# A change to a kernel

A Trainium2 kernel in raw Bass. Each change is traced through the code before it is run; then its result is given, and at the end why.

## The inputs

The reference program's inputs, by name, type and shape:

~~~text
x: float32 [6250, 128]
src: int32 [100000]
dst: int32 [100000]
edge_attr_64: float32 [100000, 64]
edge_weight: float32 [100000]
L1_gnn_ln_g: float32 [128]
L1_gnn_ln_b: float32 [128]
L1_gnn_W_l: float32 [128, 128]
L1_gnn_b_l: float32 [128]
L1_gnn_W_r: float32 [128, 128]
L1_gnn_b_r: float32 [128]
L1_gnn_att: float32 [8, 16]
L1_gnn_bias: float32 [128]
L2_gnn_W1: float32 [320, 128]
L2_gnn_b1: float32 [128]
L2_gnn_W2: float32 [128, 128]
L2_gnn_b2: float32 [128]
L2_gnn_Wn: float32 [128, 128]
L2_gnn_bn: float32 [128]
L2_gnn_gamma: float32 [128]
L2_gnn_beta: float32 [128]
L3_gnn_w_self: float32 [128, 128]
L3_gnn_b_self: float32 [128]
L3_gnn_w_neigh: float32 [128, 128]
L3_gnn_b_neigh: float32 [128]
L3_gnn_w_id: float32 [128, 128]
L3_gnn_b_id: float32 [128]
L3_gnn_a_low: float32 [128, 1]
L3_gnn_ab_low: float32 [1]
L3_gnn_a_high: float32 [128, 1]
L3_gnn_ab_high: float32 [1]
L3_gnn_a_id: float32 [128, 1]
L3_gnn_ab_id: float32 [1]
~~~

## The kernel

This version passes the check below. Parts that the changes do not touch are left out, as marked.

~~~python
from contextlib import ExitStack
import concourse.bass as bass
from concourse import mybir
F32 = mybir.dt.float32
I32 = mybir.dt.int32
U32 = mybir.dt.uint32
BF16 = mybir.dt.bfloat16
ALU = mybir.AluOpType
ACT = mybir.ActivationFunctionType
AX_X = mybir.AxisListType.X
NODES, EDGES, D, REL, HEADS = 6250, 100000, 128, 64, 8
P = 128
HC = D // HEADS
TQ = 4
NIT = 14
QB = 14
NQ = NIT * QB
NT = NQ * TQ
EPAD = NT * P
CH = 7
TP = NT // CH
NB = -(-NODES // P)
NPAD = NB * P
BT = 7
NBAT = NB // BT
QE = TQ * P
UNDER_WAY = 42
RING = 7
FILLS = RING
ONEHOT_RING = {0: 7, 1: 2, 2: 2, 3: 7}
# ... lines 31 to 38 stand in the diff
EPS = 1e-5
LRANK, SLOT, WEIGHT, FIRST = range(4)
HI, LO = range(2)
# ... lines 42 to 48 stand in the diff
                w_self, b_self, w_neigh, b_neigh, w_id, b_id,
                a_low, ab_low, a_high, ab_high, a_id, ab_id, out):
    with ExitStack() as ctx:
        def sb(name, shape, dt=F32):
            return ctx.enter_context(nc.sbuf_tensor(name, shape, dt))
        def sem(name):
# ... lines 55 to 57 left out
        part_d = dram("partial", (PROWS, ROWW))
        xl_d, a_d, x3_d = (dram(n, (NPAD, D)) for n in ("xl", "a_src", "x3"))
        xr_d, b_d = (dram(n, (XROWS + NPAD, D)) for n in ("xr_by_rank", "b_by_rank"))
        lrank_d = dram("local_rank", (NT, P), BF16)
        pen_d = dram("scan_penalties", (NT * HEADS, 2 * P))
        rank0_d = dram("first_rank", (NT, 1), I32)
        nlr_d, rdeg_d = dram("node_local_rank", (NB, P), BF16), dram("reciprocal_degree", (NB, P))
        ident = sb("ident", [P, P])
        iota_row = sb("iota_row", [P, P])
# ... lines 67 to 73 left out
        rec = sb("rec", [P, NT, 4])
        hilo = sb("hilo", [P, NT, 2], BF16)
        srct = sb("srct", [P, NT + RING * TQ], I32)
        tail_i = sb("tail_i", [TP, CH], I32)
        head_i = sb("head_i", [TP, CH], I32)
        node_row = sb("node_row", [P, NB + BT], I32)
        node_xr = sb("node_xr", [P, NB], I32)
        rank0, offs = sb("rank0", [1, NT], I32), sb("offs", [1, NT], I32)
        block_rank = sb("block_rank", [1, NB], I32)
# ... lines 83 to 96 left out
        xa = sb("xa", [P, NB, D])
        srcq = sb("srcq", [P, RING * TQ], I32)
        g = sb("g", [P, RING * TQ, D])
        work = sb("work", [P, 3 * RING * QE])
        win = work[:, 0:RING * QE].rearrange("p (r f) -> p r f", f=D)
        rel = work[:, RING * QE:2 * RING * QE].rearrange("p (s e) -> p s e", e=QE)
        lrb = work[:, 2 * RING * QE:2 * RING * QE + RING * QE // 2].bitcast(BF16).rearrange(
            "p (s e) -> p s e", e=QE)
        pen = work[0:TQ * HEADS, 2 * RING * QE + RING * QE // 2:3 * RING * QE].rearrange(
# ... lines 106 to 113 stand in the diff
        hist_b = work[:, 0:3 * CH * P].bitcast(BF16)
        wins = g[:, 0:2 * BT, :].rearrange("p (s r) f -> p s r f", r=BT)
        nodes_ph = quads[:].rearrange("p r e -> p (r e)")
        sel = nodes_ph[:, 0:2 * BT * P].rearrange("p (s r n) -> p s r n", s=2, n=P)
        rows = nodes_ph[:, 2 * BT * P:4 * BT * P].rearrange("p (s r f) -> p s r f", s=2, f=D)
        rows_2 = nodes_ph[:, 2 * BT * P:4 * BT * P].rearrange("p (r f) -> p r f", f=2 * D)
        hi1 = hist_b[:, 0:RING * TQ * NB].rearrange("p (r t e) -> p r t e", t=TQ, e=NB)
        lo1 = hist_b[:, RING * TQ * NB:RING * TQ * (NB + P)].rearrange("p (r t e) -> p r t e", t=TQ, e=P)
        alpha_s = sb("alpha_s", [P, 2, TQ * HEADS])
# ... lines 123 to 129 stand in the diff
        lrow_i, lrow = acc[0:TP, 0:NT].bitcast(I32), acc[0:TP, NT:2 * NT]
        penc = acc[0:HEADS, 2 * NT:4 * NT].rearrange("p (k t) -> p k t", k=2)
        agg = acc[:, 4 * NT:4 * NT + BT * ROWW].rearrange("p (b f) -> p b f", f=ROWW)
        part_s = acc[:, 4 * NT + BT * ROWW:4 * NT + (BT + 2 * TQ) * ROWW].rearrange("p (r t f) -> p r t f", r=2, f=ROWW)
        cmax = work[0:HEADS, 0:3 * NT].rearrange("p (k t) -> p k t", k=3)
        cexp = sb("cexp", [TP, 4, CH, HEADS])
# ... lines 136 to 140 left out
        tails = agg[0:TP]
        heads = out7[0:TP].rearrange("p b f -> p (b f)")[:, 0:CH * ROWW].rearrange("p (c f) -> p c f", f=ROWW)
        own = work[:, 0:NB * D].rearrange("p (j f) -> p j f", f=D)
        mix = work[:, NB * D:NB * D + BT * 2 * D].rearrange("p (b f) -> p b f", f=2 * D)
        mix_a = work[:, NB * D + BT * 2 * D:NB * D + 2 * BT * 2 * D].rearrange("p (b f) -> p b f", f=2 * D)
# ... lines 146 to 153 left out
        hist = sb("hist", [NB, 8, P])
        histi = sb("histi", [NB, 2, P], I32)
        nlr_s = sb("nlr_s", [NB, P], BF16)
        htot = sb("htot", [NB, 2])
# ... lines 158 to 165 left out
        def nview(buf, parts=P, dt=F32):
            v = buf[0:parts].rearrange("p b f -> p (b f)")
            return v if dt == F32 else v.bitcast(dt)
        dst_ei, wcol = nview(y7, dt=I32)[:, 0:NT], nview(x7)[:, 0:NT]
        hilo_i = nview(out7, dt=I32)[:, 0:2 * NT].rearrange("p (k t) -> p k t", k=2)
        lrank_b = nview(nt7, TP, BF16)[:, 0:CH * P].rearrange("p (c e) -> p c e", e=P)
        tsm = sb("tsm", [TP, 12, CH])
        rank0_s = sb("rank0_s", [TP, CH], I32)
        tail0_i = sb("tail0_i", [TP, 2, CH], I32)
        xr0_i = sb("xr0_i", [NB, P], I32)
# ... lines 176 to 182 stand in the diff
        consts_made, zeros_made, zeroed = sem("consts_made"), sem("zeros_made"), sem("zeroed")
        prep_pe, prep_dve, rows_ready, rows_saved, rank0_in = (
            sem(n) for n in ("prep_pe", "prep_dve", "rows_ready", "rows_saved", "rank0_in"))
        pool_step, offs_ready = sem("pool_step"), sem("offs_ready")
        tables_kept, lrow_in = sem("tables_kept"), sem("lrow_in")
# ... lines 188 to 192 left out
        partial_done, partial_copied = sem("partial_done"), sem("partial_copied")
        partial_stored = [sem(f"partial_stored{r}") for r in range(2)]
        onehot_ready = sem("onehot_ready")
# ... lines 196 to 199 left out
        slope_ready, leaky_ready, alpha_done, alpha_copied, alpha_t_done, scan_done, max_t_done = (
            sem(n) for n in ("slope_ready", "leaky_ready", "alpha_done", "alpha_copied", "alpha_t_done",
                             "scan_done", "max_t_done"))
        shift_ready, ex_ready, weighted = (sem(n) for n in ("shift_ready", "ex_ready", "weighted"))
        hidden_ready, hidden_used, messages_ready = (sem(n) for n in ("hidden_ready", "hidden_used", "messages_ready"))
        tails_in, last_tails_in, heads_in, chain_pe, chain_dve, chain_act, chain_out = (
            sem(n) for n in ("tails_in", "last_tails_in", "heads_in", "chain_pe", "chain_dve", "chain_act", "chain_out"))
# ... lines 207 to 218 left out
        def uses(n, q, ring):
            return (QB // ring) * n + q // ring
        def sweep(eng, stages, span=1, beside=None):
# ... lines 222 to 227 left out
            with eng.Fori(0, turns - 1) as m:
                for q in range(span * QB):
# ... lines 230 to 233 left out
            for q in range(span * QB):
                for stage, lead in stages:
                    if q + lead < span * QB:
# ... lines 237 to 242 left out
        assert NIT // 2 == NBAT and STEP_TABLES + COUNT_LEAD >= 2 * QB and STEP_TABLES + 4 < 2 * QB
        def is_batch(b, batch):
            return isinstance(b, int) and b == batch
        def states(b):
            if isinstance(b, int):
                return xa[:, b * BT:(b + 1) * BT, :]
            return xa[:, bass.ds(b * BT, BT), :]
        def loaded_values(engine, table, first, count, top):
            _, values = nc.values_load_multi_w_load_instructions(
                table[0:1, bass.ds(first, count)], engines=[engine], min_val=0, max_val=top,
                skip_runtime_bounds_check_because="a rank is at most the number of nodes")
# ... lines 254 to 263 left out
        def _(sp):
# ... lines 265 to 283 left out
            assert len(loads) == N_WEIGHTS
            for to, of in loads:
                sp.dma_start(to, of).then_inc(weights_in, 16)
# ... lines 287 to 291 left out
            sp.dma_start(rank0[:], rank0_d.rearrange("t o -> o t")).then_inc(rank0_in, 16)
            sp.wait_ge(rank0_in, 16)
            sp.wait_ge(partial_done, FILLS + UNDER_WAY)
            for k, of in ((0, loc), (1, lastf)):
                for c in range(CH):
                    sp.dma_start(pen_d[c * TP * HEADS:(c + 1) * TP * HEADS, k * P:(k + 1) * P].rearrange(
# ... lines 298 to 304 stand in the diff
                             zeros[:, 0:D].unsqueeze(1).broadcast_to([P, XROWS // P, D])).then_inc(zeroed, 16)
            sp.wait_ge(rows_saved, 16 * (2 + 2 * CH))
            sp.wait_ge(hist_dve, 3)
            sp.dma_start(nlr_d, nlr_s[:]).then_inc(tables_kept, 16)
            sp.dma_start(rdeg_d, hist[:, 7, :]).then_inc(tables_kept, 16)
            sp.wait_ge(tables_kept, 16 * 2)
            def load_blocks(at):
                b, layer = at % NBAT, (0, 2, 3)[at // NBAT]
                first = loaded_values(mybir.EngineType.SP, block_rank, b * BT, BT, NPAD)
                if b == 0:
                    sp.wait_ge(partial_copied, FILLS + (layer + 1) * NQ)
# ... lines 316 to 318 left out
                for r in range(BT):
                    sp.dma_start(wins[:, at % 2, r, :], acc[:, bass.ds(first[r], P)]).then_inc(block_in[at % 2], 16)
# ... lines 321 to 324 left out
            def store_node_rows(to, layer):
                with sp.Fori(0, NBAT) as b:
                    sp.wait_ge(node_out, NBAT * layer + b + 2)
                    sp.dma_start(to[bass.ds(b * (BT * P), BT * P), :].rearrange("(j k) f -> k j f", k=P),
                                 out7[:, :, 0:D]).then_inc(rows_stored, 16)
            def load_windows(l, by_rank):
                def stage(n, q):
                    i, s = n * QB + q, q % RING
                    sp.wait_ge(expanded[l], i + 1)
                    _, first = nc.values_load_multi_w_load_instructions(
                        rank0[0:1, bass.ds(i * TQ, TQ)], engines=[mybir.EngineType.SP], min_val=0, max_val=NPAD,
                        skip_runtime_bounds_check_because="a rank is below the number of nodes")
                    for t in range(TQ):
                        sp.dma_start(win[:, s * TQ + t, :], by_rank[bass.ds(first[t], P), :]).then_inc(loaded[l][s], 16)
# ... lines 339 to 341 left out
            sp.wait_ge(rank_scattered, 16 * NB)
            sweep(sp, [(load_windows(1, xr_d), 0)])
            store_node_rows(a_d, 1)
            sp.wait_ge(rank_scattered, 32 * NB)
# ... lines 346 to 360 left out
            for r in range(2):
                sp.wait_ge(partial_stored[r], 16 + 16 * NQ // 2)
        @block.gpsimd
        def _(pool):
            pool.memset(ones[:], 1.0)
            pool.memset(ones_b[:], 1.0)
            pool.memset(bias_parts[:], 0.0)
            pool.memset(ident[:], 0.0)
            pool.memset(tri[:], 1.0)
            pool.memset(trieq[:], 1.0)
# ... lines 371 to 378 stand in the diff
                               pattern=[[1, P]], channel_multiplier=-1)
            pool.affine_select(out=tri[:], in_=tri[:], compare_op=ALU.is_gt, fill=0.0, base=0,
                               pattern=[[1, P]], channel_multiplier=-1)
            pool.affine_select(out=trieq[:], in_=trieq[:], compare_op=ALU.is_ge, fill=0.0, base=0,
                               pattern=[[1, P]], channel_multiplier=-1)
            pool.affine_select(out=hmask[:], in_=hmask[:], compare_op=ALU.is_ge, fill=0.0, base=0,
                               pattern=[[-HC, HEADS]], channel_multiplier=1)
            pool.drain()
            pool.affine_select(out=hmask[:], in_=hmask[:], compare_op=ALU.is_ge, fill=0.0, base=HC - 1,
                               pattern=[[HC, HEADS]], channel_multiplier=-1)
            pool.drain()
            pool.sem_inc(consts_made, 1)
            def gather_quads(l, table):
                with pool.Fori(0, NIT) as n:
                    for q in range(QB):
                        s = q % RING
                        pool.wait_ge(src_idx_ready, NQ * l + n * QB + q + 1)
                        pool.sem_inc(pool_step, 1)
                        for t in range(TQ):
                            pool.indirect_dma_start(
                                g[:, s * TQ + t, :], None, table,
# ... lines 400 to 418 stand in the diff
                                            heads[:, c, :], None).then_inc(chain_out, 16)
                pool.wait_ge(chain_out, 16 * CH)
            def node_rows_in(b):
                pool.wait_ge(node_idx_ready, b + 1)
                pool.sem_inc(pool_step, 1)
                for r in range(BT):
                    pool.indirect_dma_start(agg[:, r, :], None, part_d,
                                            bass.IndirectOffsetOnAxis(nidx[:, r:r + 1].bitcast(U32), 0)
                                            ).then_inc(node_rows, 16)
            def rank_rows_out(l, to, b):
                pool.wait_ge(node_out, NBAT * l + b + 2)
                pool.sem_inc(pool_step, 1)
                for r in range(BT):
                    pool.indirect_dma_start(to, bass.IndirectOffsetOnAxis(xidx[:, r:r + 1].bitcast(U32), 0),
                                            out7[:, r, D:2 * D], None).then_inc(rank_scattered, 16)
            def select(layer, b):
# ... lines 435 to 437 left out
                if layer == 2:
                    if b == 0:
                        pool.wait_ge(partial_done, FILLS + 3 * NQ)
                    pool.tensor_scalar(sel[:, at % 2].rearrange("p r n -> p (r n)"), nlr[:, at % 2, :], iota_col[:, 0:1],
                                       None, ALU.is_equal).then_inc(sel_ready, 1)
                else:
                    if b == 0:
                        pool.wait_ge(partial_done, FILLS + 4 * NQ)
                    pool.wait_ge(rdr_in, 16 * (b + 1))
                    to = sel[:, at % 2].rearrange("p r n -> p (r n)")
                    pool.tensor_scalar(to, nlr[:, at % 2, :], iota_col[:, 0:1], None, ALU.is_equal)
# ... lines 449 to 475 left out
        def _(pe):
# ... lines 477 to 502 left out
            mm(bank[3][0:NB, 0:P], zeros[:, 0:NB], zeros[:, 0:P])
            def sum_partials(n, q):
                i = n * QB + q
                at = NQ + i
                pe.wait_ge(onehot_ready, at + 1)
                pe.wait_ge(weighted, i + 3)
                pe.wait_ge(partial_copied, FILLS + at)
                for t in range(TQ):
                    last = mm(part_ps(t), onehot[:, q % ONEHOT_RING[1], t, :], msg[:, q % 2, t, :])
                last.then_inc(partial_done, 1)
            def sum_ranks(l, rows_of, rows_ready):
                def stage(n, q):
                    i, r = n * QB + q, q % ONEHOT_RING[l]
                    at, to = NQ * l + i, partial_bank(l, q)
                    off = loaded_values(mybir.EngineType.PE, offs, i * TQ, TQ, QE - P)
                    pe.wait_ge(partial_copied, FILLS + at + 1 - len(PARTIAL_BANKS[l]))
                    mm(to[:, :], zeros[0:1, 0:P // 2].bitcast(BF16), ones_b[0:1, :].unsqueeze(1).broadcast_to([1, TQ, P]),
                       stop=False)
                    pe.wait_ge(onehot_ready, at + 1)
                    if rows_ready is None:
                        pe.wait_ge(gathered[q % RING], 16 * TQ * ((NQ // RING) * l + uses(n, q, RING) + 1))
                    else:
                        pe.wait_ge(rows_ready, i + 3)
                    for t in range(TQ):
                        last = mm(to[:, bass.ds(off[t], P)], rows_of(q, t), onehot[:, r, t, :], start=False, stop=t == TQ - 1)
# ... lines 528 to 531 left out
            def count(n, q):
                i, r = n * QB + q, q % RING
                pe.wait_ge(hist_ready, i + 1)
                for t in range(TQ):
                    last = mm(bank[3][0:NB, 0:P], hi1[:, r, t, :], lo1[:, r, t, :], start=False, stop=False)
                last.then_inc(hist_done, 1)
            def tails_ready(c):
                if c == 0:
                    pe.wait_ge(tails_in, 16 * (CH - 1))
                if c == CH - 1:
                    pe.wait_ge(last_tails_in, 16)
            def chain_sums():
                w, per = D + HEADS, 3
                for c2 in range(CH):
                    to = bank[c2 // per][0:TP, (c2 % per) * w:(c2 % per + 1) * w]
                    for c in range(c2 + 1):
                        last = mm(to, chain_m[:, c2 * (c2 + 1) // 2 + c, :], tails[:, c, 0:w],
                                  start=(c == 0), stop=(c == c2))
                last.then_inc(chain_pe, 1)
            def to_columns(src, w, base):
                for r in range(BT):
                    last = flip(bank[base + r // 4][:, (r % 4) * P:(r % 4 + 1) * P], src[:, r, 0:w])
                return last
            def project(done, base, w_cat, bias_row):
                for r in range(BT):
                    to = bank[base + r // 2][:, (r % 2) * 2 * D:(r % 2 + 1) * 2 * D]
# ... lines 558 to 574 left out
            def tables_on_pe(m, q):
# ... lines 576 to 580 left out
                if q == STEP_TABLES + 1:
                    pe.wait_ge(hist_dve, 1)
                    mm(bank[2][0:NB, 0:2], tri[0:NB, 0:NB], htot[:]).then_inc(hist_pe, 1)
                if q == STEP_TABLES + 3:
                    pe.wait_ge(hist_dve, 2)
                    flip(bank[2][0:1, P + 2 * NB:P + 3 * NB], htot[:, 1:2])
                    for k in range(2):
                        last = flip(bank[2][:, P + k * NB:P + (k + 1) * NB], hist[:, 5 + k, :])
# ... lines 589 to 592 left out
            pe.wait_ge(partial_copied, FILLS + NQ)
# ... lines 594 to 618 left out
            def expand_gat(n, q):
                i, r, s = n * QB + q, q % 2, q % RING
                pe.wait_ge(gathered[s], 16 * TQ * (NQ // RING + uses(n, q, RING) + 1))
# ... lines 622 to 629 left out
            def scores(n, q):
                i, r = n * QB + q, q % 2
# ... lines 632 to 636 left out
            def scores_t(n, q):
                i, r = n * QB + q, q % 2
# ... lines 639 to 641 left out
            def maxima_t(n, q):
                i, r = n * QB + q, q % 2
# ... lines 644 to 649 left out
            for c in range(CH):
                tails_ready(c)
                last = flip(bank[c // 4][0:HEADS, (c % 4) * TP:(c % 4 + 1) * TP],
                            tails[:, c, D + HEADS:ROWW])
# ... lines 654 to 667 left out
            def expand_mlp(n, q):
                i, r, s = n * QB + q, q % 2, q % RING
                pe.wait_ge(loaded[2][s], 16 * (TQ + 2) * (uses(n, q, RING) + 1))
                pe.wait_ge(onehot_t_ready[2], i + 1)
                pe.wait_ge(gathered[s], 16 * TQ * (2 * NQ // RING + uses(n, q, RING) + 1))
# ... lines 673 to 679 left out
            def second_layer(n, q):
                i, r = n * QB + q, q % 2
# ... lines 682 to 686 left out
            sweep(pe, [(second_layer, 1), (expand_mlp, 2),
                       (sum_ranks(2, lambda q, t: msg[:, q % 2, t, 0:D], messages_ready), 1)])
            pe.wait_ge(partial_copied, FILLS + 3 * NQ)
# ... lines 690 to 718 left out
            pe.wait_ge(partial_copied, FILLS + 4 * NQ)
# ... lines 720 to 727 left out
            for b in range(NBAT):
# ... lines 729 to 732 left out
                for r in range(BT):
                    to = bank[4 + r // 2][:, (r % 2) * 2 * D:(r % 2 + 1) * 2 * D]
                    mm(to, sel[:, at % 2, r, :], rows_2[:, r, :], stop=False)
                    mm(to, ident[:], own[:, b * BT + r:b * BT + r + 1, :].broadcast_to([P, 2, D]), start=False, stop=False)
# ... lines 737 to 741 left out
        def _(act):
            act.sem_inc(partial_copied, FILLS)
            act.sem_inc(alpha_copied, 2)
            act.sem_inc(ex_ready, 2)
# ... lines 746 to 752 left out
            for s in partial_stored + [rows_stored, state_stored, out_stored]:
# ... lines 754 to 758 left out
            def put_partials(n, q):
                i, r = n * QB + q, q % 2
                at = NQ + i
                act.wait_ge(partial_done, FILLS + at + 1)
                act.wait_ge(partial_stored[r], 16 * (uses(n, q, 2) + 1))
                for h in range(2):
                    last = nc.scalar.copy(part_s[:, r, 2 * h:2 * h + 2, :],
# ... lines 766 to 772 stand in the diff
                    i, s = n * QB + q, q % RING
                    act.wait_ge(used, i + 1 + ahead)
                    nc.scalar.copy(srcq[:, s * TQ:(s + 1) * TQ],
                                   srct[:, bass.ds(i * TQ + RING * TQ, TQ)]).then_inc(src_idx_ready, 1)
                return stage
            def load_columns(l):
                def stage(n, q):
                    i, s = n * QB + q, q % RING
# ... lines 781 to 783 left out
                    act.dma_start(lrb[:, s, :], bcast(lrank_d[bass.ds(i * TQ, TQ), :].rearrange("t e -> (t e)"), P)
                                  ).then_inc(loaded[l][s], 16)
                    if l == 1:
                        act.dma_start(pen[:, s, :, :].rearrange("p k e -> p (k e)"),
                                      pen_d[bass.ds(i * TQ * HEADS, TQ * HEADS), :]).then_inc(loaded[l][s], 16)
                    else:
                        act.dma_start(rel[0:REL, s, :], rel_t[:, bass.ds(i * QE, QE)]).then_inc(loaded[l][s], 16)
# ... lines 791 to 794 left out
            def columns_out(done):
                act.wait_ge(xt_done, done + 2)
                act.wait_ge(z_done, done + 1)
                nc.scalar.copy(ht7[:, 0:4, :], bank[0][:, :].rearrange("p (r n) -> p r n", n=P))
                return nc.scalar.copy(ht7[:, 4:BT, :], bank[1][:, 0:3 * P].rearrange("p (r n) -> p r n", n=P))
            def rows_out(done, base, b):
                act.wait_ge(z_done, done + 2)
                act.wait_ge(rows_stored, 16 + 16 * done)
                if not is_batch(done, 0):
                    act.wait_ge(rank_scattered, 16 * BT * done)
                for k in range(4):
                    c = 2 if k < 3 else 1
                    nc.scalar.copy(out7[:, 2 * k:2 * k + c, :],
                                   bank[base + k][:, 0:c * 2 * D].rearrange("p (r f) -> p r f", f=2 * D))
                nc.scalar.copy(xidx[:], node_xr[:, bass.ds(b * BT, BT)]).then_inc(node_out, 1)
# ... lines 810 to 816 left out
            def apply_norm(of, to, k, count, done, free=None):
# ... lines 818 to 820 left out
                for r in range(BT):
                    last = nc.scalar.activation(to[:, r, :], of[:, r, :], ACT.Identity, bias=nshift[:, k, r:r + 1],
                                                scale=rstd[:, k, r:r + 1])
                last.then_inc(done, 1)
# ... lines 825 to 845 left out
            def slopes(n, q):
                i, r = n * QB + q, q % 2
# ... lines 848 to 850 left out
            def copy_scores(n, q):
                i, r = n * QB + q, q % 2
                act.wait_ge(alpha_done, i + 3)
                act.wait_ge(shift_ready, i + 1)
                nc.scalar.copy(alpha_s[:, r, :], bank[2][:, 0:TQ * HEADS]).then_inc(alpha_copied, 1)
            def exponentials(n, q):
# ... lines 857 to 863 stand in the diff
            nc.scalar.activation(cexp[:, 0], cexp[:, 0], ACT.Exp)
            nc.scalar.activation(cexp[:, 1], cexp[:, 1], ACT.Exp)
            nc.scalar.activation(cexp[:, 2], cexp[:, 2], ACT.Exp).then_inc(chain_act, 1)
            def step(b):
                root(NBAT + b + 1)
                rows_out(NBAT + b, 2, b)
# ... lines 870 to 876 left out
            def hidden(n, q):
                i, r = n * QB + q, q % 2
# ... lines 879 to 908 left out
            def gate(z, k, count):
# ... lines 910 to 912 left out
                else:
                    nc.scalar.activation(z[:, 2, :], z[:, 1, :], ACT.Exp, scale=(1.0, -1.0)[k - 1]).then_inc(exp_ready, 1)
            def split(b, k, c):
                z = bank[OWN_BANKS[k % 2]][:, 0:c * 2 * D].rearrange("p (r f) -> p r f", f=2 * D)
                nc.scalar.copy(own[:, bass.ds(b * BT + 2 * k, c), :], z[:, :, 0:D])
# ... lines 918 to 936 left out
            sweep(act, [(refill(partial_done, 3 * NQ + FILLS), 0)], 2, own_columns)
# ... lines 938 to 981 left out
        def _(dve):
# ... lines 983 to 990 left out
            v.tensor_copy(iota_row[:], iota_i[:])
# ... lines 992 to 996 left out
            v.tensor_copy(tsm[:, 8, :], tail0_i[:, 0, :])
            v.tensor_copy(tsm[:, 9, :], tail0_i[:, 1, :])
# ... lines 999 to 1028 left out
            v.tensor_tensor(slotf, lrank, tsm[:, 4, :].unsqueeze(2).broadcast_to([TP, CH, P]), ALU.add)
# ... lines 1030 to 1043 left out
            v.tensor_copy(tail_i[:], tsm[:, 5, :])
            v.scalar_tensor_tensor(out=tsm[:, 6, :], in0=tsm[:, 5, :], scalar=float(P), in1=tsm[:, 9, :],
# ... lines 1046 to 1049 left out
            v.tensor_tensor(head_i[:], tsm[:, 6, :], tsm[:, 9, :], ALU.add)
            dve.wait_ge(prep_pe, 2)
            for field, k in ((SLOT, 0), (FIRST, 2), (LRANK, 4)):
                v.tensor_copy(rec[:, 0:4 * TP, field], bank[k][:, 0:4 * TP])
                v.tensor_copy(rec[:, 4 * TP:NT, field], bank[k + 1][:, 0:3 * TP])
            v.tensor_copy(rec[:, :, WEIGHT], wcol)
            v.tensor_copy(iota_ps, iota_row[:])
# ... lines 1057 to 1060 left out
            v.tensor_tensor(offs[:].rearrange("o (q t) -> o q t", t=TQ), rank0[:].rearrange("o (q t) -> o q t", t=TQ),
                            rank0[:].rearrange("o (q t) -> o q t", t=TQ)[:, :, 0:1].broadcast_to([1, NQ, TQ]),
                            ALU.subtract).then_inc(offs_ready, 1)
            def of_tiles(table, width, i, field):
                return table[:, bass.ds(i * TQ, TQ), field].unsqueeze(2).broadcast_to([P, TQ, width])
            def every_tile(width, i, field, table=rec):
                return (iota_ps[:, 0:width].unsqueeze(1).broadcast_to([P, TQ, width]), of_tiles(table, width, i, field))
            def accumulate(l):
                def stage(n, q):
                    i = n * QB + q
                    first = loaded_values(mybir.EngineType.DVE, rank0, i * TQ, 1, NPAD)[0]
                    window = acc[:, bass.ds(first, QE)]
                    dve.drain()
                    dve.wait_ge(partial_done, FILLS + NQ * l + i + 1)
                    v.tensor_tensor(window, partial_bank(l, q)[:, :], window, ALU.add).then_inc(partial_copied, 1)
                return stage
            def equal_slots(l):
                def stage(n, q):
                    i, to = n * QB + q, q % ONEHOT_RING[l]
                    dve.wait_ge(partial_done, FILLS + NQ * l + i + 1 - ONEHOT_RING[l])
                    v.tensor_tensor(onehot[:, to], *every_tile(P, i, LRANK), ALU.is_equal).then_inc(onehot_ready, 1)
                return stage
            def weighted_ranks(n, q):
                i, to = n * QB + q, q % ONEHOT_RING[0]
                dve.wait_ge(partial_done, FILLS + i + 1 - ONEHOT_RING[0])
                v.tensor_tensor(onehot[:, to], *every_tile(P, i, LRANK), ALU.is_equal)
# ... lines 1087 to 1100 stand in the diff
                v.tensor_tensor(hi1[:, to], *every_tile(NB, i, HI, hilo), ALU.is_equal)
                v.tensor_tensor(lo1[:, to], *every_tile(P, i, LO, hilo), ALU.is_equal).then_inc(hist_ready, 1)
            def transposed_one_hots(l, per_quad):
                def stage(n, q):
                    i, r, s = n * QB + q, q % 2, q % RING
                    dve.wait_ge(loaded[l][s], 16 * per_quad * (uses(n, q, RING) + 1))
                    dve.wait_ge(expanded[l], i + 1 + RING - 2)
                    v.tensor_scalar(onehot_t[:, r, :], lrb[:, s, :], iota_col[:, 0:1], None,
                                    ALU.is_equal).then_inc(onehot_t_ready[l], 1)
                return stage
            def norm_stats(of, k=0):
                for r in range(BT):
                    v.bn_stats(bst[:, r, :], of[:, r, :])
# ... lines 1114 to 1135 left out
            def layer_norm(to, of, count):
                norm_stats(of)
                norm_scale(count)
                for r in range(BT):
                    v.tensor_scalar(to[:, r, :], of[:, r, :], mv[:, 0, r, 0:1], rstd[:, 0, r:r + 1], ALU.subtract, ALU.mult)
                dve.drain()
            def next_indices(b):
                v.tensor_copy(nidx[:], node_row[:, bass.ds(b * BT + BT, BT)]).then_inc(node_idx_ready, 1)
            def bc7(v2):
                return v2.unsqueeze(1).broadcast_to([P, BT, D])
            def tables(m, q):
                if not is_batch(m, NIT // 2 - 1):
                    return
                if q == STEP_WEIGHTS:
                    dve.wait_ge(weights_in, 16 * N_WEIGHTS)
                    v.tensor_copy(lnb3[:], lnb[:, 0:1].broadcast_to([P, 3])).then_inc(prep_dve, 1)
                high, rest, middle = (nview(buf, 3)[:, 0:5 * D] for buf in (x7, h7, y7))
# ... lines 1153 to 1161 left out
                for k, part, of in ((0, high, biases[:]), (1, middle, rest)):
                    if q == STEP_WEIGHTS + 4 + 2 * k:
                        v.tensor_copy(bias_parts[0:3], of)
# ... lines 1165 to 1167 left out
                        v.tensor_tensor(rest, of, part, ALU.subtract)
# ... lines 1169 to 1178 left out
                if q == STEP_TABLES:
                    dve.wait_ge(hist_done, RING + NQ)
                    v.tensor_copy(hist[:, 0, :], bank[3][0:NB, 0:P])
                    dve.drain()
                    v.tensor_scalar(hist[:, 1, :], hist[:, 0, :], 0.0, None, ALU.is_gt)
                    dve.drain()
                    v.tensor_reduce(htot[:, 0:1], hist[:, 0, :], AX_X, ALU.add)
                    v.tensor_reduce(htot[:, 1:2], hist[:, 1, :], AX_X, ALU.add)
                    v.tensor_tensor_scan(hist[:, 2, :], hist[:, 0, :], zeros[0:NB, 0:P], 0.0, ALU.add, ALU.max)
                    v.tensor_tensor_scan(hist[:, 3, :], hist[:, 1, :], zeros[0:NB, 0:P], 0.0, ALU.add, ALU.max)
                    v.tensor_copy(hist[:, 4, :], xr0_i[:])
                    dve.drain()
                    dve.sem_inc(hist_dve, 1)
                if q == STEP_TABLES + 2:
                    dve.wait_ge(hist_pe, 1)
                    v.tensor_copy(htot[:], bank[2][0:NB, 0:2])
                    v.scalar_tensor_tensor(out=hist[:, 6, :], in0=hist[:, 3, :], scalar=-1.0 - NO_RANK, in1=hist[:, 1, :],
                                           op0=ALU.add, op1=ALU.mult)
                    dve.drain()
                    v.tensor_scalar(nlr_s[:], hist[:, 6, :], NO_RANK, None, ALU.add)
                    v.tensor_scalar(hist[:, 2, :], hist[:, 2, :], htot[:, 0:1], -1.0, ALU.add, ALU.add)
                    v.scalar_tensor_tensor(out=hist[:, 3, :], in0=hist[:, 3, :], scalar=htot[:, 1:2], in1=hist[:, 1, :],
                                           op0=ALU.add, op1=ALU.subtract)
                    dve.drain()
                    v.tensor_copy(histi[:, 0, :], hist[:, 2, :])
                    v.tensor_copy(histi[:, 1, :], hist[:, 3, :])
                    dve.drain()
                    v.tensor_scalar(histi[:, 0, :], histi[:, 0, :], 7, 7, ALU.arith_shift_right, ALU.logical_shift_left)
                    v.tensor_scalar(histi[:, 1, :], histi[:, 1, :], P - 1, None, ALU.bitwise_and)
                    dve.drain()
                    v.tensor_copy(hist[:, 5, :], histi[:, 0, :])
                    v.tensor_copy(hist[:, 2, :], histi[:, 1, :])
# ... lines 1211 to 1217 stand in the diff
                    dve.drain()
                    v.tensor_tensor(hist[:, 5, :], hist[:, 5, :], hist[:, 1, :], ALU.mult)
                    v.tensor_tensor(hist[:, 6, :], hist[:, 6, :], hist[:, 4, :], ALU.add)
                    dve.drain()
                    v.tensor_scalar(hist[:, 5, :], hist[:, 5, :], float(ZROW), None, ALU.add)
                    dve.drain()
                    dve.sem_inc(hist_dve, 1)
                if q == STEP_TABLES + 4:
                    dve.wait_ge(hist_pe, 2)
                    v.tensor_copy(node_row[:, 0:NB], bank[2][:, P:P + NB])
                    v.tensor_copy(node_row[:, NB:NB + BT], bank[2][:, P:P + BT])
                    v.tensor_copy(node_xr[:], bank[2][:, P + NB:P + 2 * NB])
                    v.tensor_copy(block_rank[:], bank[2][0:1, P + 2 * NB:P + 3 * NB])
# ... lines 1231 to 1235 left out
            dve.wait_ge(partial_done, FILLS + NQ)
            def select(at):
# ... lines 1238 to 1240 left out
                v.tensor_scalar(sel[:, at % 2].rearrange("p r n -> p (r n)"), nlr[:, at % 2, :], iota_col[:, 0:1],
                                None, ALU.is_equal).then_inc(sel_ready, 1)
# ... lines 1243 to 1286 left out
            v.tensor_tensor(penc[:, 0, 1:], lrow[0:HEADS, 1:], lrow[0:HEADS, 0:NT - 1], ALU.not_equal)
            v.tensor_tensor(penc[:, 1, 0:NT - 1], lrow[0:HEADS, 1:], lrow[0:HEADS, 0:NT - 1], ALU.not_equal)
            for c2 in range(CH):
                for c in range(c2 + 1):
                    v.tensor_scalar(chain_m[:, c2 * (c2 + 1) // 2 + c, :], lrow[:, c2 * TP:(c2 + 1) * TP],
                                    dlast[:, c:c + 1], None, ALU.is_equal)
            dve.drain()
            v.tensor_scalar(penc[:, 0, 1:], penc[:, 0, 1:], -BIG, None, ALU.mult)
            v.tensor_scalar(penc[:, 1, 0:NT - 1], penc[:, 1, 0:NT - 1], -BIG, None, ALU.mult)
# ... lines 1296 to 1299 left out
            def leaky(n, q):
                i, r = n * QB + q, q % 2
# ... lines 1302 to 1304 left out
            def run_maxima(n, q):
                i, r, s = n * QB + q, q % 2, q % RING
                dve.wait_ge(alpha_t_done, i + 1)
                dve.wait_ge(max_t_done, i + 1)
                v.tensor_tensor_scan(fwd[:], pen[:, s, 0, :], bank[(3, 6)[r]][0:TQ * HEADS, 0:P],
                                     -BIG, ALU.add, ALU.max)
                dve.drain()
                v.tensor_tensor_scan(seg_max[:, r, ::-1], pen[:, s, 1, ::-1], fwd[:, ::-1],
                                     -BIG, ALU.add, ALU.max).then_inc(scan_done, 1)
# ... lines 1314 to 1332 stand in the diff
            sweep(dve, [(weigh, 1), (run_maxima, 2), (leaky, 4), (one_hots, 2), (shift, 2),
                        (transposed_one_hots(1, TQ + 2), 6)])
            tail_m, head_m = tails[:, :, D + HEADS:], heads[:, :, D + HEADS:]
            dve.wait_ge(chain_pe, 1)
            dve.wait_ge(heads_in, 16 * CH)
            v.tensor_copy(cmax[:, 0, 0:4 * TP], bank[0][0:HEADS, 0:4 * TP])
            v.tensor_copy(cmax[:, 0, 4 * TP:NT], bank[1][0:HEADS, 0:3 * TP])
# ... lines 1340 to 1355 left out
            def per_head(buf, c0, c1):
                return buf[:, c0:c1, 0:D].rearrange("p c (h k) -> p c h k", k=HC)
            def over_channels(k, c0, c1):
                return cexp[:, k, c0:c1, :].unsqueeze(3).broadcast_to([TP, c1 - c0, HEADS, HC])
            for buf, k in ((tails, 0), (heads, 2)):
                v.tensor_tensor(per_head(buf, 0, CH), per_head(buf, 0, CH), over_channels(k, 0, CH), ALU.mult)
                v.tensor_tensor(buf[:, :, D:D + HEADS], buf[:, :, D:D + HEADS], cexp[:, k], ALU.mult)
# ... lines 1363 to 1366 left out
            for k in range(3):
                c0, c1 = 3 * k, min(CH, 3 * k + 3)
                z = bank[k][0:TP, 0:(c1 - c0) * (D + HEADS)].rearrange("p (c f) -> p c f", f=D + HEADS)
                v.tensor_tensor(per_head(tails, c0, c1), per_head(z, 0, c1 - c0), over_channels(1, c0, c1), ALU.mult)
                v.tensor_tensor(tails[:, c0:c1, D:D + HEADS], z[:, :, D:], cexp[:, 1, c0:c1, :], ALU.mult)
            dve.drain()
            v.tensor_tensor(heads[:, :, 0:D + HEADS], heads[:, :, 0:D + HEADS], tails[:, :, 0:D + HEADS], ALU.add)
            dve.drain()
            dve.sem_inc(chain_dve, 1)
            with dve.Fori(0, NBAT) as b:
# ... lines 1377 to 1381 left out
                v.tensor_tensor(y7[:].rearrange("p b (h c) -> p b h c", c=HC),
                                agg[:, :, 0:D].rearrange("p b (h c) -> p b h c", c=HC),
                                rden[:].unsqueeze(3).broadcast_to([P, BT, HEADS, HC]), ALU.mult)
# ... lines 1385 to 1389 left out
                dve.drain()
                v.scalar_tensor_tensor(out=y7[:], in0=states(b), scalar=2.0, in1=y7[:], op0=ALU.mult, op1=ALU.add)
                dve.drain()
                dve.wait_ge(xt_done, NBAT + b + 1)
                layer_norm(h7, y7, NBAT + b)
                v.tensor_copy(states(b), h7[:])
# ... lines 1396 to 1402 stand in the diff
            dve.drain()
            def messages(n, q):
                i, r = n * QB + q, q % 2
                dve.wait_ge(hidden_used, i + 3)
                dve.wait_ge(partial_done, FILLS + 2 * NQ + i - 1)
                to = msg[:, r, :, 0:D]
                v.tensor_tensor(to, bank[2 + r][:, :].rearrange("p (t f) -> p t f", f=D),
                                b2_b[:].unsqueeze(1).broadcast_to([P, TQ, D]), ALU.add)
# ... lines 1411 to 1451 left out
            def score(z, k, count):
# ... lines 1453 to 1466 left out
                v.tensor_tensor(z[:, 0, :].rearrange("p (b k) -> p b k", k=k), z[:, 0, :].rearrange("p (b k) -> p b k", k=k),
                                ab.unsqueeze(1).broadcast_to([P, BT, k]), ALU.add)
# ... lines 1469 to 1487 left out
            def own_gate(b, q):
# ... lines 1489 to 1502 left out
                if q == STEP_MIX:
                    sigmoid(z_id, 3 * b)
                    v.tensor_tensor(y7[:], y7[:], z_id[:, 3, :].unsqueeze(2).broadcast_to([P, BT, D]), ALU.mult)
# ... lines 1506 to 1513 left out
            def dots(b):
                dve.wait_ge(mix_copied, b + 2)
                v.tensor_tensor(mix_a, mix, a_b[:, 0:2 * D].unsqueeze(1).broadcast_to([P, BT, 2 * D]), ALU.mult)
                dve.drain()
                v.tensor_reduce(z_mix[:, 0, :], mix_a.rearrange(parts, k=2), AX_X, ALU.add)
            def gates(b):
# ... lines 1520 to 1527 left out
                v.tensor_tensor(mix_a.rearrange(parts, k=2), mix.rearrange(parts, k=2),
                                z_mix[:, 3, :].unsqueeze(2).broadcast_to([P, BT * 2, D]), ALU.mult)
# ... lines 1530 to 1545 left out
def kernel(**inputs):
# ... lines 1547 to 1552 left out
    dst = flat("dst", EPAD, NODES)
    edge = np.asarray([NODES + 1], dst.dtype)
    src = flat("src", EPAD, 0).reshape(NT, P).T
    arrays = {
        "x": flat("x", NPAD, 0),
        "src_e": np.concatenate([src, src[:, 0:RING * TQ]], axis=1),
        "dst_t": dst.reshape(NT, P),
        "prev_t": np.concatenate([edge, dst[:-1]]).reshape(NT, P),
        "next_t": np.concatenate([dst[1:], edge]).reshape(NT, P),
        "dst_e": dst.reshape(NT, P).T,
        "last_row": dst.reshape(NT, P)[:, P - 1],
        "weight_e": flat("edge_weight", EPAD, 0).reshape(NT, P).T,
        "rel_t": flat("edge_attr_64", EPAD, 0).T,
# ... lines 1566 to 1580 left out
~~~

## The check

Each version is built for the chip and then run in the instruction-level simulator with its race detector on. The run must end, and the outputs must be finite and agree with the reference within bounds. A version can fail by a data race, a semaphore race, a deadlock, NaN or inf, wrong values, a read of memory that it has not written, or a refusal by the build. The simulator fills memory that was never written with NaN and refuses most reads of bytes that still belong to an earlier tile.

## Change 1, to the kernel above

~~~diff
--- before.py
+++ after.py
@@ -31,8 +31,8 @@
 PARTIAL_BANKS = {0: (4, 5, 6, 0), 2: (4, 6), 3: (4, 6, 5, 2)}
 IOTA_BANK = 7
 ROWW = D + 2 * HEADS
-ZROW = EPAD + NT
-PROWS = EPAD + 7 * P
+ZROW, ZROWS = NT, 7 * P
+PROWS = ZROWS + EPAD
 XROWS = NPAD + P
 BIG = 1.0e38
 SLOPE = 0.15
@@ -42,7 +42,7 @@
 HIST_LEAD, COUNT_LEAD = 7, 5
 ACCW = NPAD + QE
 NO_RANK = 255.0
-assert NT * P >= EDGES and NB % BT == 0 and NT % CH == 0 and QB % RING == 0 and ZROW < PROWS
+assert NT * P >= EDGES and NB % BT == 0 and NT % CH == 0 and QB % RING == 0 and ZROW < ZROWS
 def gnn_program(nc, x, src_e, dst_t, prev_t, next_t, dst_e, last_row, weight_e, rel_t,
                 ln_g, ln_b, W_l, b_l, W_r, b_r, att, bias,
                 W1, b1, W2, b2, Wn, bn, gamma, beta,
@@ -106,8 +106,6 @@
             "p (s k e) -> p s k e", k=2, e=P)
         nlr = work[:, 3 * RING * QE - BT * P:3 * RING * QE].bitcast(BF16).rearrange("p (s n) -> p s n", s=2)
         chain_m = work[0:TP, RING * QE:RING * QE + CH * (CH + 1) // 2 * TP].rearrange("p (k t) -> p k t", t=TP)
-        crec = sb("crec", [P, 2, TQ, 4])
-        cfirst = sb("cfirst", [P, 2, TQ])
         quads = sb("quads", [P, 8, QE])
         onehot = quads[:].rearrange("p r (t e) -> p r t e", e=P)
         onehot_t, slope, hid = quads[:, 2:4, :], quads[:, 4:6, :], quads[:, 6:8, :]
@@ -123,7 +121,6 @@
         fwd = sb("fwd", [TQ * HEADS, P])
         seg_max = sb("seg_max", [TQ * HEADS, 2, P])
         shifted = sb("shifted", [P, 2, TQ * HEADS])
-        ex = sb("ex", [P, 2, TQ * HEADS])
         msg = sb("msg", [P, 2, TQ, ROWW])
         rdr = msg[:].rearrange("p r t f -> p (r t f)")[:, 0:BT * P]
         acc = sb("acc", [P, ACCW])
@@ -176,7 +173,7 @@
         bank = [ctx.enter_context(nc.psum_tensor(f"bank{i}", [P, 512], F32)) for i in range(8)]
         def partial_bank(l, q):
             return bank[PARTIAL_BANKS[l][q % len(PARTIAL_BANKS[l])]]
-        iota_ps = bank[IOTA_BANK][:, 0:P]
+        iota_ps = bank[IOTA_BANK][:, 2 * P:3 * P]
         def part_ps(t):
             return bank[4 + t // 2][:, (t % 2) * ROWW:(t % 2 + 1) * ROWW]
         tables_in, src_in, x_in, weights_in = (sem(n) for n in ("tables_in", "src_in", "x_in", "weights_in"))
@@ -298,7 +295,7 @@
                         "(p h) e -> p h e", h=HEADS), of[:, c, :].unsqueeze(1).broadcast_to([TP, HEADS, P])
                     ).then_inc(rows_saved, 16)
             sp.wait_ge(zeros_made, 1)
-            sp.dma_start(part_d[EPAD:, :].rearrange("(p r) f -> p r f", p=P),
+            sp.dma_start(part_d[0:ZROWS, :].rearrange("(p r) f -> p r f", p=P),
                          zeros[:, 0:ROWW].unsqueeze(1).broadcast_to([P, 7, ROWW])).then_inc(zeroed, 16)
             for to in (xr_d, b_d):
                 sp.dma_start(to[0:XROWS, :].rearrange("(p r) f -> p r f", p=P),
@@ -371,8 +368,8 @@
             pool.memset(hmask[:], 1.0)
             pool.iota(iota_i[:], [[1, P]], base=0, channel_multiplier=0)
             pool.iota(iota_ci[:], [[0, 1]], base=0, channel_multiplier=1)
-            pool.iota(tail0_i[:, 0, :], [[P * TP, CH]], base=0, channel_multiplier=P)
-            pool.iota(tail0_i[:, 1, :], [[TP, CH]], base=EPAD, channel_multiplier=1)
+            pool.iota(tail0_i[:, 0, :], [[P * TP, CH]], base=ZROWS, channel_multiplier=P)
+            pool.iota(tail0_i[:, 1, :], [[TP, CH]], base=0, channel_multiplier=1)
             pool.iota(xr0_i[:], [[1, P]], base=XROWS, channel_multiplier=P)
             pool.drain()
             pool.affine_select(out=ident[:], in_=ident[:], compare_op=ALU.not_equal, fill=1.0, base=0,
@@ -400,19 +397,21 @@
                                 bass.IndirectOffsetOnAxis(srcq[:, s * TQ + t:s * TQ + t + 1].bitcast(U32), 0),
                             ).then_inc(gathered[s], 16)
             def chain():
-                early = (CH - 1) * TP
-                def rows_in(buf, idx, c, of, done):
-                    pool.indirect_dma_start(buf[:, c, :], None, of,
+                early = (CH - 1) * TP // TQ
+                def rows_in(buf, idx, c, quads_in, done):
+                    pool.indirect_dma_start(buf[:, c, :], None, part_d[0:ZROWS + quads_in * QE, :],
                                             bass.IndirectOffsetOnAxis(idx[:, c:c + 1].bitcast(U32), 0)).then_inc(done, 16)
                 for r in range(2):
-                    pool.wait_ge(partial_stored[r], 16 + 16 * (early // TQ // 2))
+                    pool.wait_ge(partial_stored[r], 16 + 16 * (early // 2))
                 for c in range(CH - 1):
-                    rows_in(tails, tail_i, c, part_d[0:early * P, :], tails_in)
+                    rows_in(tails, tail_i, c, early, tails_in)
+                pool.wait_ge(partial_stored[0], 16 + 16 * (early // 2 + 1))
+                for c in range(CH - 1):
+                    rows_in(heads, head_i, c, early + 1, heads_in)
                 for r in range(2):
                     pool.wait_ge(partial_stored[r], 16 + 16 * NQ // 2)
-                rows_in(tails, tail_i, CH - 1, part_d, last_tails_in)
-                for c in range(CH):
-                    rows_in(heads, head_i, c, part_d, heads_in)
+                rows_in(tails, tail_i, CH - 1, NQ, last_tails_in)
+                rows_in(heads, head_i, CH - 1, NQ, heads_in)
                 pool.wait_ge(chain_dve, 4)
                 for c in range(CH):
                     pool.indirect_dma_start(part_d, bass.IndirectOffsetOnAxis(head_i[:, c:c + 1].bitcast(U32), 0),
@@ -766,7 +765,7 @@
                                           bank[4 + h][:, 0:2 * ROWW].rearrange("p (t f) -> p t f", f=ROWW))
                 last.then_inc(partial_copied, 1)
                 act.wait_ge(partial_copied, FILLS + at + 1)
-                act.dma_start(part_d[bass.ds(i * QE, QE), :].rearrange("(t s) f -> s t f", s=P),
+                act.dma_start(part_d[bass.ds(i * QE + ZROWS, QE), :].rearrange("(t s) f -> s t f", s=P),
                               part_s[:, r, :, :]).then_inc(partial_stored[r], 16)
             def refill(used, ahead):
                 def stage(n, q):
@@ -857,7 +856,8 @@
                 i, r = n * QB + q, q % 2
                 act.wait_ge(shift_ready, i + 3)
                 act.wait_ge(weighted, i + 1)
-                nc.scalar.activation(ex[:, r, :], shifted[:, r, :], ACT.Exp).then_inc(ex_ready, 1)
+                nc.scalar.activation(msg[:, r, :, D:D + HEADS], shifted[:, r, :].rearrange("p (t h) -> p t h", h=HEADS),
+                                     ACT.Exp).then_inc(ex_ready, 1)
             sweep(act, [(slopes, 4), (copy_scores, 3), (put_partials, 0), (refill(weighted, 2), 1),
                         (load_columns(1), RING + 1), (exponentials, 2)])
             act.wait_ge(chain_dve, 2)
@@ -1087,14 +1087,9 @@
                 dve.drain()
                 v.tensor_tensor(onehot[:, to], onehot[:, to], of_tiles(rec, P, i, WEIGHT), ALU.mult).then_inc(onehot_ready, 1)
             def one_hots(n, q):
-                i, r, to = n * QB + q, q % 2, q % ONEHOT_RING[1]
-                v.tensor_copy(crec[:, r], rec[:, bass.ds(i * TQ, TQ), :])
-                dve.drain()
+                i, to = n * QB + q, q % ONEHOT_RING[1]
                 dve.wait_ge(partial_done, FILLS + NQ + i + 1 - ONEHOT_RING[1])
-                for t in range(TQ):
-                    last = v.tensor_scalar(onehot[:, to, t, :], iota_row[:], crec[:, r, t, SLOT:SLOT + 1],
-                                           None, ALU.is_equal)
-                last.then_inc(onehot_ready, 1)
+                v.tensor_tensor(onehot[:, to], *every_tile(P, i, SLOT), ALU.is_equal).then_inc(onehot_ready, 1)
             def hist_one_hots(n, q):
                 i, to = n * QB + q, q % RING
                 dve.wait_ge(hist_done, i + 1)
@@ -1211,7 +1206,7 @@
                     v.tensor_tensor(hist[:, 6, :], hist[:, 3, :], hist[:, 4, :], ALU.subtract)
                     v.tensor_scalar(hist[:, 7, :], hist[:, 0, :], 1.0, None, ALU.max)
                     dve.drain()
-                    v.scalar_tensor_tensor(out=hist[:, 5, :], in0=hist[:, 5, :], scalar=float(-ZROW), in1=hist[:, 2, :],
+                    v.scalar_tensor_tensor(out=hist[:, 5, :], in0=hist[:, 5, :], scalar=float(ZROWS - ZROW), in1=hist[:, 2, :],
                                            op0=ALU.add, op1=ALU.add)
                     v.tensor_tensor(hist[:, 6, :], hist[:, 6, :], hist[:, 1, :], ALU.mult)
                     v.reciprocal(hist[:, 7, :], hist[:, 7, :])
@@ -1314,19 +1309,16 @@
             def shift(n, q):
                 i, r = n * QB + q, q % 2
                 top = bank[7][:, 0:TQ * HEADS]
-                v.tensor_copy(cfirst[:, r, :], rec[:, bass.ds(i * TQ, TQ), FIRST])
-                dve.drain()
                 dve.wait_ge(max_t_done, i + 3)
                 dve.wait_ge(ex_ready, i + 1)
                 dve.wait_ge(partial_done, FILLS + NQ + i - 1)
                 v.tensor_tensor(msg[:, r, :, D + HEADS:], top.rearrange("p (t h) -> p t h", h=HEADS),
-                                cfirst[:, r, :].unsqueeze(2).broadcast_to([P, TQ, HEADS]), ALU.mult)
+                                of_tiles(rec, HEADS, i, FIRST), ALU.mult)
                 v.tensor_tensor(shifted[:, r, :], alpha_s[:, r, :], top, ALU.subtract).then_inc(shift_ready, 1)
             def weigh(n, q):
                 i, r, s = n * QB + q, q % 2, q % RING
                 dve.wait_ge(ex_ready, i + 3)
-                exr = ex[:, r, :].rearrange("p (t h) -> p t h", h=HEADS)
-                v.tensor_copy(msg[:, r, :, D:D + HEADS], exr)
+                exr = msg[:, r, :, D:D + HEADS]
                 v.tensor_tensor(msg[:, r, :, 0:D].rearrange("p t (h c) -> p t h c", c=HC),
                                 g[:, s * TQ:(s + 1) * TQ, :].rearrange("p t (h c) -> p t h c", c=HC),
                                 exr.unsqueeze(3).broadcast_to([P, TQ, HEADS, HC]), ALU.mult).then_inc(weighted, 1)
@@ -1396,7 +1388,6 @@
                 dve.drain()
                 dve.sem_inc(norm_ready, 1)
             v.memset(rel[REL:P, :, :], 0.0).then_inc(rel_cleared, 1)
-            v.tensor_copy(iota_ps, iota_row[:])
             for r in range(2):
                 dve.wait_ge(partial_stored[r], 16 + 16 * NQ // 2)
             v.memset(acc[:], 0.0)
~~~

### Trace

1. The hunks in order.
- Constants: `ZROWS` = 896, `ZROW` = 784, `PROWS` = 896 + 100352. The zero rows move to the front of `part_d`.
- The assert becomes 784 < 896.
- `crec`, `cfirst` and `ex` are dropped.
- `iota_ps` moves to columns 256:384 of bank 7.
- The SP zero fill covers `part_d[0:896]`.
- `tail0_i` bases become 896 and 0.
- `chain`: the source of each gather is bounded, and six head gathers move earlier, behind a wait on `partial_stored[0]`.
- `put_partials` stores at `i*QE + 896`.
- `exponentials` writes `msg[:, r, :, 128:136]`.
- `one_hots` becomes one `tensor_tensor` reading `iota_ps` and `rec`.
- The `hist[:, 5]` scalar becomes 112.
- `shift` reads `rec` directly; its copy and drain go.
- `weigh` reads `msg`; its copy goes.
- The second `v.tensor_copy(iota_ps, iota_row[:])` goes.

2. Row numbers. A node with edges gets tile·128 + 112 + slot + 784 = 896 + tile·128 + slot, which matches the store offset. A node without edges gets row 784, inside the zero fill. The dummy head rows are 112c + p, at most 783, so the scatter misses row 784. The last store, i = 195, ends at 896 + 196·512 = 101248 = `PROWS`. The tail base rises by 896 together with the data.

3. Early tails. `early` = 672 // 4 = 168. `partial_stored[r]` starts at 16, since trip i = 0 waits for 16·(0+1). The wait 16 + 16·84 covers 84 stores per semaphore, which are quads 0 to 167. The bound 896 + 168·512 = 86912 ends exactly there.

4. Early heads. The wait 16 + 16·85 on `partial_stored[0]` adds quad 168. Can a later store fill that count? Quad 170 has uses = 85 and waits for 16·86 = 1376, the same value, before it issues. Only one store per semaphore is in flight, so the count is exact. The printed `scalar=float(P)` suggests that a head row lies in the next tile: tile 671 points into tile 672, in quad 168, inside the bound of 169 quads. The rest of the index arithmetic (lines 1046 to 1049) is left out. `heads_in` still totals 16·7.

5. Is `heads` (in `out7`) free earlier? `rows_out` uses `out7` in the node phase of layer 0. SP waits for `rank_scattered` 16·NB before the layer-1 windows, and the stores of quads up to 168 depend on those windows. The row stores have their own `rows_stored` semaphore, and their wait before layer 1 is in lines that are left out. The old tails already started at this point, and the heads now start one quad later.

6. `exponentials` now writes `msg` slot r at columns 128:136. The readers of those columns for quad i−2 are `weigh` on the DVE and `sum_partials` on the PE.
- `weighted` starts at 2, since `sum_partials` waits for i + 3 on quad i. So `act.wait_ge(weighted, i + 1)` means that `weigh` of quad i−2 has finished.
- Is the PE read of quad i−2 ordered before the write? ACT has no direct wait on `partial_done`. It does wait for `shift_ready` ≥ i + 3.
- `copy_scores` waits for `shift_ready` ≥ i + 1 at i = 0, before any shift can run, so the semaphore is offset by 2 and i + 3 names the `shift` of quad i.
- That `shift` carries `dve.wait_ge(partial_done, FILLS + NQ + i - 1)`. `put_partials` shows that quad j is done at FILLS + NQ + j + 1, so this value means quad i−2 is done.
- For i = 2 the wait is 7 + 196 + 1 = 204, which is quad 0. For i = 195 it is 397, which is quad 193. The chain PE → DVE → ACT closes the suspicion.

7. Reads of the new `msg` columns. `weigh` waits for `ex_ready` ≥ i + 3, with the preset of 2, so it follows the `exponentials` of quad i. The PE waits for `weighted` ≥ i + 3, which follows that. The `shift` write to columns 136:144 is disjoint from 128:136 and is issued before the instruction that raises `shift_ready`. Inside `weigh` the output 0:128 and the input 128:136 do not overlap.

8. Does `iota_ps` survive layer 1? The Trainium skill, "PSUM — Partial Sum Buffer", states that a `first_mm` matmul clears bits, not data, so a PE write to bank 7 at columns 0:32 (`top`) leaves columns 256:384 intact. The old second copy existed because columns 0:128 were overwritten. Whether `part_ps`, `project` or the left-out stages write bank 7 elsewhere: `part_ps` uses banks 4 and 5, and the final phase writes `bank[4 + 6 // 2]` = bank 7 at columns 0:256, which stops just short of 256. The bases of `project` are left out, but base 4 gives the same 0:256.

9. Bank 7 during layer 1. `one_hots` now reads `iota_ps` on the DVE in the same sweep in which the PE writes `top` into bank 7. The body of `maxima_t` (lines 644 to 649) is left out. The printed `shift` waits for `max_t_done` ≥ i + 3 and then reads `bank[7][:, 0:32]` on all 128 partitions. The same page says that a PE write and a DVE read on one bank and quadrant collide even at disjoint columns.

10. Is that pair ordered? The DVE order per step is weigh(q+1), run_maxima(q+2), leaky(q+4), one_hots(q+2), shift(q+2), transposed_one_hots(q+6).
- `run_maxima` of quad j raises `scan_done` once `seg_max` is written. The PE transposes it into bank 7 and raises `max_t_done`, which `shift` of j awaits at j + 3.
- Between those two instructions stands `one_hots` of j. Its only wait is `partial_done` ≥ 7 + 196 + j − 1, which concerns `sum_partials` of quad j−2.
- The write of quad j lies after `scan_done` of j and before the wait in `shift` of j, and the read in `one_hots` lies in that same window.
- For j = 0 the wait is 202, already met by `partial_done` ≥ FILLS + NQ = 203 from layer 0.
- For j = 10 the wait is 212, for quad 8. The DVE passes `weigh` 9 and `run_maxima` 10 in the same step, so that wait does not imply `max_t_done` of quad 10.
- Could the PE write be held until after `one_hots`? The lines left out are unchanged, and in the old code `one_hots` touched only SBUF. The printed PE wait on `onehot_ready` belongs to `sum_partials` and orders only what follows it in the PE queue; the PE sweep order is left out.
- No printed line orders the DVE read of bank 7 against the PE write of `top`.

11. Remaining places. The removed drains in `shift` and `one_hots` protected only `cfirst` and `crec`. Each new `tensor_tensor` takes one PSUM input and one SBUF input, which is legal. `rec[..., SLOT]` and `rec[..., FIRST]` are written in the prologue. SBUF use shrinks.

12. Weighing. Indices, semaphore counts and the `msg` reuse close as far as the printed lines show. The open fault is in step 10: `one_hots` reads bank 7 in the window where the PE writes the maxima into bank 7, on the same quadrants, with no wait between them. It arises on every quad of layer 1, before the chain runs. The doubt is the unseen PE order and the disjoint bytes. The forecast is a PSUM bank conflict, reported as a data race.

Verdict before the run: it fails with a data race (chance of passing: 35 in 100).

### Result

The version failed with a data race.

~~~text
PsumBankConflict: PSUM bank conflict (core 0): PE WRITE(bank7) and the earlier DVE READ(bank7) both use PSUM bank 7, partitions 0-31, and nothing orders them: the earlier instruction is DVE instruction #1351 and engine PE is only synchronized with DVE instructions through #1349.
Prior Instruction I-18473 : DVE TensorTensor wait:S[partial_done]>=202 out=[dt.float32@quads_set:[[4096, 128], [1, 512]]] in=[dt.float32@bank7_set+256:[[512, 128], [0, 4], [1, 128]], dt.float32@rec_set+1:[[3136, 128], [4, 4], [0, 128]]] op=AluOpType.is_equal  update:S[onehot_ready]++1
Current Instruction I-7425 :  PE Matmult wait:S[shift_ready]>=2 out=[dt.float32@bank7_set:[[512, 128], [1, 32]]] in=[dt.float32@ident_set:[[128, 32], [1, 32]], dt.float32@seg_max_set:[[256, 32], [1, 128]]] start_tensor_calc=True stop_tensor_calc=True tile_size=(32, 128) tile_position=(0, 0)  update:S[max_t_done]++1
~~~

## Trying a fix

Step 10 found this fault. DVE instruction #1351 is `one_hots` of quad 0: `partial_done` >= 202, input `bank7_set+256`. The PE Matmult writing `bank7_set` columns 0:32 waits for `shift_ready` >= 2 and knows DVE only through #1349. The one-hot input must leave bank 7; `iota_row` holds the same values in SBUF.

~~~diff
--- before.py
+++ after.py
@@ -1090,5 +1090,6 @@
                 i, to = n * QB + q, q % ONEHOT_RING[1]
                 dve.wait_ge(partial_done, FILLS + NQ + i + 1 - ONEHOT_RING[1])
-                v.tensor_tensor(onehot[:, to], *every_tile(P, i, SLOT), ALU.is_equal).then_inc(onehot_ready, 1)
+                v.tensor_tensor(onehot[:, to], iota_row[:].unsqueeze(1).broadcast_to([P, TQ, P]),
+                                of_tiles(rec, P, i, SLOT), ALU.is_equal).then_inc(onehot_ready, 1)
             def hist_one_hots(n, q):
                 i, to = n * QB + q, q % RING
~~~

`one_hots` stays one instruction and now reads only SBUF, with both inputs starting at partition 0, so the reported pair on bank 7 is gone. No semaphore count or space total moves. The remaining risk is what the first fault hid: `iota_ps` at columns 256:384 must survive left-out writers of bank 7 until layers 2 and 3. A pass is likely. Chance of passing: 77 in 100.

The patched version passed the check.

The pass confirms that taking `iota_ps` out of `one_hots` ends the conflict, and that the early heads, the `msg` writes and `iota_ps` at 256:384 hold together in the simulator (the patched version was not run on a chip). The patch cures the fault without a new wait. It gives up only the PSUM source of the layer-1 one-hots.

## Why change 1 failed

The rule that decides the case comes from the Trainium skill, "PSUM — Partial Sum Buffer": two engines on one bank and quadrant at once collide, even at disjoint columns. Before the change `one_hots` read only SBUF, and the read of `top` in `shift` was protected by its wait for `max_t_done`. On a chip, by that page, an overlap there raises `PSUM_COLLISION` and returns wrong data.

The trace in hindsight. Steps 9 and 10 decided it; the reported pair is the one of j = 0 in step 10, where the wait for 202 orders `one_hots` neither before nor after the PE write of `top`.

Step 6 is false where it says "ACT has no direct wait on `partial_done`". `put_partials`, at lead 0 in the same ACT sweep, waits for `partial_done` ≥ FILLS + NQ + i + 1 on its own quad, and it stands before `exponentials` at lead 2, so that wait already covers quad i−2 of the `exponentials` that follows. The conclusion of step 6 holds.

Both doubts of step 12 are settled: disjoint columns still conflict, and the PE order does not hold the write back. Steps 4, 5, 8, 9 and 10 rested in part on left-out lines. The patched version keeps the changes of steps 2 to 8, and its pass agrees with step 8 that `iota_ps` survives layer 1 without the second copy.

To carry over. When a change adds or moves an access to a PSUM bank, list every other engine's access to the same 32-partition quadrants of that bank that could overlap it in time, and find what orders each pair. Choosing free columns of the bank keeps the data apart but does not prevent the collision.
